# A change to a kernel

A Trainium2 kernel in raw Bass. Each change is traced through the code before it is run; then its result is given, and at the end why.

## The inputs

The reference program's inputs, by name, type and shape:

~~~text
x: float32 [128, 128, 128]
adj: int32 [128, 128, 128]
nodemask: float32 [128, 128]
L0_gnn_W: float32 [128, 128]
L0_gnn_a: float32 [32]
L1_gnn_W: float32 [128, 128]
L1_gnn_a: float32 [256, 1]
L2_gnn_W_fwd: float32 [128, 128]
L2_gnn_W_bwd: float32 [128, 128]
L2_gnn_W_loop: float32 [128, 128]
L2_gnn_Wg_fwd: float32 [128, 128]
L2_gnn_Wg_bwd: float32 [128, 128]
L2_gnn_Wg_loop: float32 [128, 128]
L2_gnn_b_fwd: float32 [39, 128]
L2_gnn_b_bwd: float32 [39, 128]
L2_gnn_b_loop: float32 [1, 128]
L2_gnn_bg_fwd: float32 [39, 128]
L2_gnn_bg_bwd: float32 [39, 128]
L2_gnn_bg_loop: float32 [1, 128]
L3_gnn_Wq: float32 [4, 128, 32]
L3_gnn_Wk: float32 [4, 128, 32]
L3_gnn_Wv: float32 [4, 128, 32]
L3_gnn_Wo: float32 [128, 128]
L3_gnn_bo: float32 [128]
~~~

## The kernel

This version passes the check below. Parts that the changes do not touch are left out, as marked.

~~~python
import math
import concourse.bass as bass
from concourse import mybir
from contextlib import ExitStack
F32 = mybir.dt.float32
BF16 = mybir.dt.bfloat16
I32 = mybir.dt.int32
ALU = mybir.AluOpType
ACT = mybir.ActivationFunctionType
AX_X = mybir.AxisListType.X
B = 128
N = 128
D = 128
EPS = 1e-5
NG = 4
T = B // NG
RING = 4
BANK = 512
LOOP0, LOOP1 = 2, 30
def need(eng, sem, value):
    if isinstance(value, int) and value <= 0:
        return
    eng.wait_ge(sem, value)
# ... lines 24 to 32 left out
def known(t):
    return isinstance(t, int)
def constants(nc, tsb, sem, sb, pb, c, k):
    k["ident"] = sb("ident", [N, N], F32)
# ... lines 37 to 58 left out
    if True:
# ... lines 60 to 72 left out
        loaded, cast, zeroed, made, mult = (sem(f"const_{n}") for n in ("loaded", "cast", "zeroed", "made", "mult"))
        summed, root = sem("const_summed"), sem("const_root")
        rowed = sem("const_rowed")
        loads = [(k["ident"], c["ident"]), (k["w0"], c["w0"]), (w0t, c["w0t"]), (w1, c["w1"]), (k["w1t"], c["w1t"]),
# ... lines 77 to 79 left out
        rows = 0
        with nc.Block() as block:
# ... lines 82 to 94 left out
            def _(dve):
# ... lines 96 to 103 left out
                for n, p in zip(("pick1", "pick2"), picks):
                    nc.vector.tensor_copy(k[n][:, :, :], p[:, :].rearrange("p (r o) -> p r o", o=1).to_broadcast([N, 4, N]))
                dve.wait_ge(loaded, 16 * len(loads))
                nc.vector.tensor_copy(k["identb"][:, :], k["ident"][:, :])
# ... lines 108 to 131 left out
                nc.vector.tensor_copy(k["wa1rep"][:, :], pb[0][:, 16:17].to_broadcast([D, N]))
# ... lines 133 to 139 left out
            @block.scalar
            def _(act):
                act.wait_ge(summed, 1)
                nc.scalar.activation(k["ebound"][:, :], pb[1][:, 0:2], ACT.Sqrt, scale=1.01 * D).then_inc(root, 1)
            @block.tensor
            def _(pe):
                pe.wait_ge(loaded, 16 * len(loads))
                pe.wait_ge(made, 1)
                nc.tensor.matmul(pb[0][:, 0:16], w0t[:, :], a0blk[:, :, :].rearrange("p e h -> p (e h)"), start=True, stop=True)
                nc.tensor.matmul(pb[0][:, 16:18], w1[:, :], a1c[:, :], start=True, stop=True)
# ... lines 150 to 161 stand in the diff
    xt = sb("xt0", [D, RING, NG, N], F32)
    adj = sb("adj0", [N, RING, NG, N], BF16)
    es = sb("es0", [N, RING, 66], F32)
    one = sb("one0", [N, 1], F32)
    parts = sb("parts0", [N, 2, 8, 32], BF16)
    rest = sb("rest0", [N, 8, 8], F32)
    top = sb("top0", [N, 2], F32)
    top1 = sb("top10", [1, 2], F32)
    rows = sb("rows0", [N, RING, 3 * N + 8], BF16)
# ... lines 171 to 181 stand in the diff
    with nc.Block() as block:
        @block.sync
        def _(sp):
            def load_xt(n, slot):
                need(sp, s["w"], n - 3)
                sp.dma_start(xt[:, slot, :, :], xt_dgn[:, bass.ds(n * NG, NG), :]).then_inc(xt_in[slot], 16)
            def load_x(n, slot):
                need(sp, s["y_out"], n - 3)
                sp.dma_start(xr[:, slot, :, :], x_ngd[:, bass.ds(n * NG, NG), :]).then_inc(x_in[slot], 16)
            for n in range(RING):
# ... lines 192 to 203 left out
        def _(pool):
            def load_adj(n, slot):
                need(pool, s["p"], NG * (n - 3))
                pool.dma_start(adj[:, slot, :, :], adjt[:, bass.ds(n * NG, NG), :]).then_inc(adj_in[slot], 16)
            def split(n, slot):
                e = es[:, slot, 0:64].rearrange("p (a r) -> p a r", r=8)
                c = parts[:, slot % 2]
                need(pool, s["es"], n + 1)
                need(pool, s["rt"], n - 1)
                nc.gpsimd.tensor_tensor(c[:, :, 0:8], e, one[:, :].rearrange("p (a r) -> p a r", a=1).to_broadcast([N, 8, 8]), ALU.mult).then_inc(s["hi"], 1)
                need(pool, s["hi"], n + 1)
                nc.gpsimd.tensor_tensor(rest[:, :, :], e, c[:, :, 0:8], ALU.subtract).then_inc(s["rest"], 1)
            def split_low(n, slot):
                c = parts[:, slot % 2]
                need(pool, s["rest"], n + 1)
                nc.gpsimd.tensor_tensor(c[:, :, 8:16], rest[:, :, :], one[:, :].rearrange("p (a r) -> p a r", a=1).to_broadcast([N, 8, 8]), ALU.mult).then_inc(s["mid"], 1)
# ... lines 220 to 226 stand in the diff
            for n in range(2):
                load_adj(n, n)
            nc.gpsimd.memset(one[:, :], 1.0)
            nc.gpsimd.memset(parts[:, :, :, 24:32], 0.0).then_inc(s["set"], 1)
            for n in range(3):
                split(n, n)
                split_low(n, n)
            def step(t, slot, lap):
                a2, a3, c0 = (slot + 2) % RING, (slot + 3) % RING, (slot - 1) % RING
                in2 = not known(t) or t + 2 < T
                in3 = not known(t) or t + 3 < T
                if in3:
                    split(t + 3, a3)
                if not known(t) or t >= 1:
                    residual(t - 1, c0, lap - (1 if slot == 0 else 0))
# ... lines 242 to 248 left out
        def _(act):
            def copy_e(n, slot):
                need(act, s["e"], n + 1)
                nc.scalar.copy(es[:, slot, :], E[:, 0:66]).then_inc(s["es"], 1)
            def bases(n, slot):
                need(act, s["es"], n + 3)
                need(act, s["q"], NG * (n - 1))
                sh = es[:, (slot + 2) % RING, 64:66]
                nc.scalar.activation(yv[:, slot % 2, :, hd].rearrange("p (a h) -> p a h", h=4),
                                     es[:, slot, 0:64].rearrange("p (a k h) -> p a k h", k=2, h=4)[:, :, 1, :], ACT.Exp,
                                     bias=sh[:, 1:2], scale=0.2).then_inc(s["b"], 1)
                nc.scalar.activation(floor[:, slot % 2:slot % 2 + 1], sh[:, 0:1], ACT.Exp).then_inc(s["floor"], 1)
            def evac_rows(n, slot):
                need(act, s["rt"], n + 1)
                nc.scalar.copy(rows[:, slot, 0:3 * N], E[:, 128:128 + 3 * N]).then_inc(s["rows"], 1)
# ... lines 264 to 269 stand in the diff
            copy_e(2, 2)
            bases(0, 0)
            exps(0, 0, 0)
            evac_rows(1, 1)
# ... lines 274 to 279 stand in the diff
                exps(t, 2, slot)
# ... lines 281 to 289 stand in the diff
                need(dve, s["es"], n + 1)
                nc.vector.reduce_max(top[:, slot % 2:slot % 2 + 1], es[:, slot, 0:64], AX_X).then_inc(s["top"], 1)
            def top_all(n, slot):
                need(dve, s["rows"], n + 1)
                nc.vector.reduce_max(top1[0:1, slot % 2:slot % 2 + 1], rows[0:1, slot, 2 * N:3 * N + 1], AX_X).then_inc(s["top1"], 1)
            def values(n, slot):
                need(dve, s["w"], n + 1)
                need(dve, s["b"], n + 1)
                y = yv[:, slot % 2]
                nc.vector.tensor_tensor(y[:, :, 0:hd], W[:, :].rearrange("p (r d) -> p r d", d=hd), y[:, :, hd:w].to_broadcast([N, NG * H, hd]),
                                        ALU.mult).then_inc(s["y"], 1)
            def weights(n, g, slot, lap):
                if g == 0:
                    need(dve, adj_in[slot], 16 * (lap + 1))
                    need(dve, s["floor"], n + 1)
                need(dve, s["ex"], NG * n + g + 1)
                need(dve, s["q"], NG * n + g - 1)
# ... lines 307 to 322 stand in the diff
                for g in range(NG):
                    at = n * NG + g
                    nc.vector.bn_stats(stats[:, bass.ds(at, 1), :].rearrange("p o d -> p (o d)"),
                                       yres[:, bass.ds(at, 1), :].rearrange("p o d -> p (o d)"))
# ... lines 327 to 334 stand in the diff
                    top_all(n, n)
            values(0, 0)
            def step(t, slot, lap):
# ... lines 338 to 344 stand in the diff
                weights(t, 2, slot, lap)
                if not known(t) or t + 2 < T:
# ... lines 347 to 357 stand in the diff
        def _(pe):
            def e_columns(n, slot, lap):
                need(pe, s["es"], n)
                need(pe, s["rows"], n - 1)
                if not known(n) or n < T:
                    need(pe, xt_in[slot], 16 * (lap + 1))
                    for g in range(NG):
                        ins = nc.tensor.matmul(e_ps[:, g * 16:(g + 1) * 16], xt[:, slot, g, :], k["wa0p"][:, :], start=True, stop=True,
                                               skip_group_check=True)
                if not known(n) or n >= 2:
                    need(pe, s["top1"], n - 1)
                    for a, weight in enumerate((weight_16, weight_02)):
                        ins = nc.tensor.matmul(b_col[:, a:a + 1], weight[:, :], top1[0:1, slot % 2:slot % 2 + 1], start=True, stop=True,
                                               skip_group_check=True)
                ins.then_inc(s["e"], 1)
            def e_rows(n, slot):
                need(pe, s["lo"], n + 1)
                need(pe, s["top"], n + 1)
                need(pe, s["es"], n + 2)
                for a in range(2):
                    nc.tensor.matmul(r_ps[:, a * N:(a + 1) * N], parts[:, slot % 2, 4 * a:4 * a + 4, :].rearrange("p a r -> p (a r)"),
                                     k["identb"][:, :], start=True, stop=True, skip_group_check=True)
                nc.tensor.matmul(b_row, top[:, slot % 2:slot % 2 + 1], k["ident"][:, :], start=True, stop=True,
                                 skip_group_check=True).then_inc(s["rt"], 1)
            def hidden(n, slot):
                need(pe, s["y"], n)
                for g in range(NG):
                    ins = nc.tensor.matmul(W[:, g * D:(g + 1) * D], xt[:, slot, g, :], k["w0"][:, :], start=True, stop=True)
                ins.then_inc(s["w"], 1)
            def scores(n, g, slot):
                kk = NG * n + g
                if g == 0:
                    need(pe, s["rows"], n + 1)
                need(pe, s["p"], kk - 1)
                at = [slice(32 * (2 * (g % 2) + half), 32 * (2 * (g % 2) + half) + 32) for half in range(2)]
                for half in range(2):
                    nc.tensor.matmul(S[g % 2][:, half * BANK:(half + 1) * BANK], rows[at[half], slot, g // 2 * N:(g // 2 + 1) * N],
                                     k["pick2"][at[half], :, :].rearrange("p h n -> p (h n)"), start=True, stop=False, skip_group_check=True)
                for h in range(4):
                    for half in range(2):
                        c = half * BANK + h * N
                        ins = nc.tensor.matmul(S[g % 2][:, c:c + N], k["pick1"][at[half], h, :], rows[at[half], slot, g // 2 * N:(g // 2 + 1) * N],
                                               start=False, stop=(h == 3), skip_group_check=True)
                ins.then_inc(s["s"], 1)
# ... lines 402 to 414 stand in the diff
            e_rows(0, 0)
            e_columns(2, 2, 0)
            hidden(0, 0)
            scores(0, 0, 0)
            scores(0, 1, 0)
            e_rows(1, 1)
            def step(t, slot, lap):
                a1, a2, a3, c0 = (slot + 1) % RING, (slot + 2) % RING, (slot + 3) % RING, (slot - 1) % RING
                in1 = not known(t) or t + 1 < T
                if not known(t) or t >= 1:
                    attend(t - 1, 3, c0)
                scores(t, 2, slot)
# ... lines 427 to 432 stand in the diff
                    e_rows(t + 2, a2)
# ... lines 434 to 444 stand in the diff
    v = sb(f"sv{L}", [N, B], F32)
    me, ve, mo, vo = (stats[:, :, n] for n in (1, 2, 4, 5))
    with nc.Block() as block:
        @block.vector
        def _(dve):
            nc.vector.tensor_tensor(mean[:, :], me, mo, ALU.add).then_inc(s["link"], 1)
            nc.vector.tensor_tensor(d[:, :], me, mo, ALU.subtract).then_inc(s["link"], 1)
            nc.vector.tensor_tensor(v[:, :], ve, vo, ALU.add).then_inc(s["link"], 1)
            dve.wait_ge(s["link"], 3)
# ... lines 454 to 459 left out
            nc.vector.reciprocal(rstd[:, :], v[:, :]).then_inc(s["link"], 1)
# ... lines 461 to 467 left out
def normalized(nc, dve, s, xr, yres, mean, rstd, n, slot):
    for g in range(NG):
        at = n * NG + g
        ins = nc.vector.tensor_scalar(xr[:, slot, g, :], yres[:, bass.ds(at, 1), :].rearrange("p o d -> p (o d)"),
                                      mean[:, bass.ds(at, 1)], rstd[:, bass.ds(at, 1)], ALU.subtract, ALU.mult)
    ins.then_inc(s["ln"], 1)
def single(nc, sb, sem, pb, k, yres, stats, mean, rstd, nmr, dmin, adjt):
    w, R8 = D + 1, 8
    XT, AB = pb[0], [pb[1], pb[6]]
    WE, Q = (pb.pair(b).rearrange("p (g f) -> p g f", g=NG)[:, :, 0:w] for b in (2, 4))
    xt = sb("xt1", [D, 2, NG * N], F32)
# ... lines 479 to 481 left out
    yv = sb("yv1", [N, 2, NG, w], F32)
    pp = sb("pp1", [N, 2, NG * N], F32)
    rec = sb("rec1", [N, 2, NG], F32)
    oo = sb("oo1", [N, 2, NG * D], F32)
    ee = sb("ee1", [N, 2, NG * D], F32)
    s = {n: sem(f"l1_{n}") for n in "ln xt_tr xt ab a we bc y p q rec dmin o e z y_out".split()}
    adj_in = [sem(f"l1_adj_in{r}") for r in range(R8)]
    end = 26
    def flat(at):
        return yres[:, bass.ds(at, 1), :].rearrange("p o d -> p (o d)")
    with nc.Block() as block:
        @block.gpsimd
        def _(pool):
            def load_adj(n, slot):
                need(pool, s["p"], n - 3)
                pool.dma_start(adj[:, slot, :, :], adjt[:, bass.ds(n * NG, NG), :]).then_inc(adj_in[slot], 16)
            def residual(n, slot):
                need(pool, s["z"], n + 1)
                nc.gpsimd.tensor_tensor(yres[:, bass.ds(n * NG, NG), :], oo[:, slot % 2].rearrange("p (g d) -> p g d", g=NG), xr[:, slot],
                                        ALU.add).then_inc(s["y_out"], 1)
            for n in range(3):
                load_adj(n, n)
            def step(t, slot, lap):
# ... lines 505 to 511 left out
        def _(act):
            def normalize(n, slot):
                need(act, s["y_out"], n - 5)
                for g in range(NG):
                    at = n * NG + g
                    ins = nc.scalar.activation(xr[:, slot, g, :], flat(at), ACT.Identity, bias=nmr[:, bass.ds(at, 1)], scale=rstd[:, bass.ds(at, 1)])
                ins.then_inc(s["ln"], 1)
            def evac_xt(n, slot):
                need(act, s["xt_tr"], n + 1)
                need(act, s["we"], n - 1)
                nc.scalar.copy(xt[:, slot % 2, :], XT[:, :]).then_inc(s["xt"], 1)
# ... lines 523 to 525 left out
            def column_exp(n, slot):
# ... lines 527 to 530 left out
                nc.scalar.activation(yv[:, slot % 2, :, D], e2, ACT.Exp, bias=k["mneg"][:, :]).then_inc(s["bc"], 1)
            def elu(n, slot):
                need(act, s["o"], n + 1)
                nc.scalar.activation(ee[:, slot % 2, :], oo[:, slot % 2, :], ACT.Exp, bias=k["minusone"][:, :]).then_inc(s["e"], 1)
# ... lines 535 to 545 left out
            def step(t, slot, lap):
# ... lines 547 to 559 left out
        def _(dve):
            def values(n, slot):
                need(dve, s["bc"], n + 1)
                y = yv[:, slot % 2]
                nc.vector.scalar_tensor_tensor(y[:, :, 0:D], WE[:, :, 0:D], 1.0, y[:, :, D:w].to_broadcast([N, NG, D]),
                                               ALU.add, ALU.mult).then_inc(s["y"], 1)
            def weights(n, slot, lap):
                need(dve, s["a"], n + 1)
                need(dve, adj_in[slot], 16 * (lap + 1))
                need(dve, s["q"], n - 1)
                for g in range(NG):
                    ins = nc.vector.scalar_tensor_tensor(pp[:, slot % 2, g * N:(g + 1) * N], AB[slot % 2][:, g * N:(g + 1) * N],
                                                         cc[:, slot % 2, g:g + 1], adj[:, slot, g, :], ALU.max, ALU.mult)
                ins.then_inc(s["p"], 1)
            def denominators(n, slot):
                need(dve, s["q"], n + 1)
                den = Q[:, :, D]
                nc.vector.reciprocal(rec[:, slot % 2], den).then_inc(s["rec"], 1)
                need(dve, s["dmin"], n)
                nc.vector.tensor_tensor(dmin[:, 0:NG], dmin[:, 0:NG], den, ALU.min).then_inc(s["dmin"], 1)
            def divide(n, slot):
                need(dve, s["rec"], n + 1)
                need(dve, s["y_out"], n - 1)
                nc.vector.tensor_tensor(oo[:, slot % 2, :].rearrange("p (g d) -> p g d", d=D), Q[:, :, 0:D],
                                        rec[:, slot % 2].rearrange("p (g o) -> p g o", o=1).to_broadcast([N, NG, D]),
                                        ALU.mult).then_inc(s["o"], 1)
            def elu(n, slot):
                need(dve, s["e"], n + 1)
                o = oo[:, slot % 2, :]
                nc.vector.scalar_tensor_tensor(o, ee[:, slot % 2, :], 1.0, o, ALU.min, ALU.max).then_inc(s["z"], 1)
            def statistics(n, slot):
                need(dve, s["y_out"], n + 1)
                for g in range(NG):
                    at = n * NG + g
                    nc.vector.bn_stats(stats[:, bass.ds(at, 1), :].rearrange("p o d -> p (o d)"), flat(at))
            values(0, 0)
            weights(0, 0, 0)
            def step(t, slot, lap):
                if not known(t) or t + 1 < T:
                    values(t + 1, (slot + 1) % R8)
                    weights(t + 1, (slot + 1) % R8, lap + (slot + 1) // R8)
# ... lines 601 to 605 left out
                divide(t, slot)
# ... lines 607 to 611 left out
        def _(pe):
            def transpose_x(n, slot):
                need(pe, s["ln"], n + 1)
                need(pe, s["xt"], n)
                for g in range(NG):
                    ins = nc.tensor.transpose(XT[:, g * N:(g + 1) * N], xr[:, slot, g, :], k["ident"][:, :])
                ins.then_inc(s["xt_tr"], 1)
            def expand(n, slot):
# ... lines 620 to 624 left out
                for g in range(NG):
                    ins = nc.tensor.matmul(WE[:, g, :], xt[:, slot % 2, g * N:(g + 1) * N], k["w1e"][:, :], start=True, stop=True,
                                           skip_group_check=True)
                ins.then_inc(s["we"], 1)
            def attend(n, slot):
# ... lines 630 to 632 left out
                for g in range(NG):
                    ins = nc.tensor.matmul(Q[:, g, :], pp[:, slot % 2, g * N:(g + 1) * N], yv[:, slot % 2, g, :],
# ... lines 635 to 648 left out
def relational(nc, sb, sem, pb, k, yres, stats, mean, rstd, adjbad, adj_mgn):
    PT, HG, O = pb[0], [pb.pair(1), pb.pair(3)], [pb[5], pb[6]]
    xr = sb("x2", [N, RING, NG, D], F32)
    xt = sb("xt2", [D, 2, NG, N], F32)
# ... lines 653 to 656 left out
    vp = [sb(f"v{p}2", [N, 2, NG, D], BF16) for p in ("hi", "mid", "lo")]
    sq = sb("sq2", [N, NG * N], BF16)
    s = {n: sem(f"l2_{n}") for n in "ln xt_tr xt hg tanh v vhi vrest vmid vlo o y_out y1 check".split()}
    adj_in = [sem(f"l2_adj_in{r}") for r in range(RING)]
    y1 = sb("y12", [N, NG, D], F32)
    with nc.Block() as block:
        @block.gpsimd
        def _(pool):
            def load_adj(n, slot):
                need(pool, s["o"], n - 3)
                need(pool, s["check"], n - 3)
                pool.dma_start(adj[:, slot, :, :], adj_mgn[:, bass.ds(n * NG, NG), :]).then_inc(adj_in[slot], 16)
            def rest(n, slot):
# ... lines 670 to 673 left out
            def low(n, slot):
# ... lines 675 to 689 left out
        def _(act):
            def evac_xt(n, slot):
                need(act, s["xt_tr"], n + 1)
                need(act, s["hg"], n - 1)
                nc.scalar.copy(xt[:, slot % 2].rearrange("p g n -> p (g n)"), PT[:, :]).then_inc(s["xt"], 1)
# ... lines 695 to 699 left out
            def high(n, slot):
                need(act, s["v"], n + 1)
                need(act, s["o"], n - 1)
                nc.scalar.copy(vp[0][:, slot % 2], vv[:, slot % 2]).then_inc(s["vhi"], 1)
            def mid(n, slot):
                need(act, s["vrest"], n + 1)
                nc.scalar.copy(vp[1][:, slot % 2], vrest[:, slot % 2]).then_inc(s["vmid"], 1)
            def check(n, slot, lap):
                need(act, adj_in[slot], 16 * (lap + 1))
                need(act, s["check"], n)
                nc.scalar.activation(sq[:, :], adj[:, slot].rearrange("p g n -> p (g n)"), ACT.Square, bias=k["minushalf"][:, :],
                                     accum_out=adjbad[:, bass.ds(n, 1)]).then_inc(s["check"], 1)
# ... lines 712 to 729 left out
        def _(dve):
# ... lines 731 to 739 left out
            def finish(n, slot):
                need(dve, s["o"], n + 1)
                nc.vector.scalar_tensor_tensor(yres[:, bass.ds(n * NG, NG), :], O[slot % 2].rearrange("p (g d) -> p g d", g=NG), 0.0,
                                               xr[:, slot, :, :], ALU.max, ALU.add).then_inc(s["y_out"], 1)
# ... lines 744 to 770 left out
                    ins = nc.tensor.transpose(PT[:, g * N:(g + 1) * N], xr[:, slot, g, :], k["ident"][:, :])
# ... lines 772 to 799 left out
def heads(nc, sb, sem, pb, k, yres, stats, mean, rstd, rsum, adjt):
    H, E = 4, 32
    SCALE = E ** -0.5
    LN40 = 40.0 * math.log(2.0)
    S = [pb[h] for h in range(H)]
    XV, QO, KD, WF = pb[4], pb[5], pb[6], pb[7]
    xr = sb("x3", [N, RING, NG, D], F32)
    xt = sb("xt3", [D, 2, NG * N], F32)
# ... lines 808 to 817 left out
    pp = sb("pp3", [N, 2, H, NG * N], F32)
# ... lines 819 to 824 left out
    rec = sb("rec3", [D, 2, NG * N], F32)
    on = sb("on3", [D, 2, NG * N], F32)
    s = {n: sem(f"l3_{n}") for n in ("set ln xt_tr xt q qt kk kt v va q2 k2 f fm frow f1 fall nb nota s p o den log rec on "
                                     "w y_out").split()}
    adj_in = [sem(f"l3_adj_in{r}") for r in range(RING)]
    with nc.Block() as block:
        @block.gpsimd
        def _(pool):
            def load_adj(n, slot):
                need(pool, s["nota"], n - 3)
                pool.dma_start(adj[:, slot, :].rearrange("p (g n) -> p g n", g=NG),
                               adjt[:, bass.ds(n * NG, NG), :]).then_inc(adj_in[slot], 16)
# ... lines 837 to 851 left out
        def _(act):
            def evac_xt(n, slot):
                need(act, s["xt_tr"], n + 1)
                need(act, s["v"], n - 1)
                nc.scalar.copy(xt[:, slot % 2, :], XV[:, :]).then_inc(s["xt"], 1)
            def evac_q(n, slot):
# ... lines 858 to 860 left out
                nc.scalar.copy(qt[:, slot % 2, :], QO[:, :]).then_inc(s["qt"], 1)
# ... lines 862 to 868 left out
            def reciprocals(n, slot):
# ... lines 870 to 874 left out
                nc.scalar.activation(rec[:, slot % 2, :], lden[:, :], ACT.Exp, scale=-1.0, bias=shift[:, :],
                                     accum_out=rsum[:, bass.ds(n, 1)]).then_inc(s["rec"], 1)
# ... lines 877 to 880 left out
            act.wait_ge(s["set"], 1)
# ... lines 882 to 893 left out
        def _(dve):
# ... lines 895 to 911 left out
            def bound(n, slot):
                need(dve, s["f"], n + 1)
                need(dve, s["frow"], n - 1)
                nc.vector.reduce_max(fm[:, slot % 2:slot % 2 + 1], WF[:, :], AX_X).then_inc(s["fm"], 1)
            def bound_max(n, slot):
                need(dve, s["frow"], n + 1)
                need(dve, s["fall"], n - 1)
                nc.vector.reduce_max(f1[0:1, slot % 2:slot % 2 + 1], frow, AX_X).then_inc(s["f1"], 1)
# ... lines 920 to 923 left out
            def divide(n, slot):
                need(dve, s["o"], n + 1)
                need(dve, s["rec"], n + 1)
                need(dve, s["w"], n - 1)
                nc.vector.tensor_tensor(on[:, slot % 2, :], QO[:, :], rec[:, slot % 2, :], ALU.mult).then_inc(s["on"], 1)
            def finish(n, slot):
                need(dve, s["w"], n + 1)
                nc.vector.tensor_tensor(yres[:, bass.ds(n * NG, NG), :], WF[:, :].rearrange("p (g d) -> p g d", g=NG),
                                        xr[:, slot, :, :], ALU.add).then_inc(s["y_out"], 1)
# ... lines 933 to 940 left out
            nc.vector.tensor_scalar(far[:, :], k["ident"][:, :], -2.0 ** 100, None, ALU.mult)
            nc.vector.memset(shift[:, :], LN40)
            nc.vector.memset(onesh[:, :], 1.0).then_inc(s["set"], 1)
# ... lines 944 to 947 left out
            def step(t, slot, lap):
                a1, a3, c0 = (slot + 1) % RING, (slot + 3) % RING, (slot - 1) % RING
# ... lines 950 to 973 left out
        def _(pe):
# ... lines 975 to 979 left out
                    ins = nc.tensor.transpose(XV[:, g * N:(g + 1) * N], xr[:, slot, g, :], k["ident"][:, :])
# ... lines 981 to 1000 left out
            def bound_row(n, slot):
                need(pe, s["fm"], n + 1)
                nc.tensor.matmul(frow, fm[:, slot % 2:slot % 2 + 1], k["ident"][:, :], start=True, stop=True).then_inc(s["frow"], 1)
# ... lines 1004 to 1006 left out
            def scores(n, slot):
# ... lines 1008 to 1013 left out
                for g in range(NG):
                    c = slice(g * N, (g + 1) * N)
                    for h in range(H):
                        r = slice(h * E, (h + 1) * E)
                        ins = nc.tensor.matmul(S[h][:, c], kt[r, slot % 2, c], qt[r, slot % 2, c], start=False, stop=(g == NG - 1),
                                               skip_group_check=True)
# ... lines 1020 to 1029 left out
            def denominators(n, slot):
                need(pe, s["kt"], min(n + 2, T) if known(n) else n + 2)
                for h in range(H):
                    ins = nc.tensor.matmul(KD[h * E:(h + 1) * E, :], onesh[:, :], pp[:, slot % 2, h, :], start=True, stop=True,
                                           skip_group_check=True)
                ins.then_inc(s["den"], 1)
# ... lines 1036 to 1051 left out
            pe.wait_ge(s["set"], 1)
            def step(t, slot, lap):
                a1, a2, c0 = (slot + 1) % RING, (slot + 2) % RING, (slot - 1) % RING
# ... lines 1055 to 1074 left out
def write_out(nc, sb, sem, yres, mean, rstd, out_ngd):
    xo = sb("xo", [N, RING, NG, D], F32)
    s = {n: sem(f"out_{n}") for n in ("ln",)}
    out_done = [sem(f"out_done{r}") for r in range(RING)]
    with nc.Block() as block:
# ... lines 1080 to 1088 left out
        def _(sp):
            with sp.Fori(0, T // RING) as i:
                for r in range(RING):
                    sp.wait_ge(s["ln"], i * RING + r + 1)
                    sp.dma_start(out_ngd[:, bass.ds((i * RING + r) * NG, NG), :], xo[:, r, :, :]).then_inc(out_done[r], 16)
            for r in range(RING):
                sp.wait_ge(out_done[r], 16 * (T // RING))
class General:
    def __init__(self, nc, sb, pb, k, c, out_ngd):
        self.nc, self.pb, self.k, self.c, self.out = nc, pb, k, c, out_ngd
# ... lines 1099 to 1103 left out
        self.xt = sb("g_xt", [D, N], F32)
# ... lines 1105 to 1123 left out
    def sems(self, sem, stage):
        self.own, self.operands, self.product, self.arguments, self.activated, self.loaded, self.stored = (
            sem(f"{stage}_{n}") for n in "own operands product arguments activated loaded stored".split())
        self.counts = dict.fromkeys(("own", "product", "activated"), 0)
    def link(self, ins):
        self.counts["own"] += 1
        ins.then_inc(self.own, 1)
        self.nc.vector.wait_ge(self.own, self.counts["own"])
# ... lines 1132 to 1139 left out
    def prepare(self, nc, tsb, sem):
        k, c = self.k, self.c
        self.sems(sem, "prepare")
# ... lines 1143 to 1170 left out
    def dve_softmax(self, dve, scores, slope, scale):
# ... lines 1172 to 1177 left out
        self.link(nc.vector.reduce_max(sm[:, 0:1], e[:, :], AX_X))
        self.by_act(nc.vector.tensor_scalar(e[:, :], e[:, :], sm[:, 0:1], None, ALU.subtract))
        self.link(nc.vector.tensor_tensor(e2[:, :], e2[:, :], self.mask[:, :], ALU.mult))
        self.link(nc.vector.reduce_sum(sm[:, 1:2], e2[:, :], AX_X))
        self.link(nc.vector.reciprocal(sm[:, 2:3], sm[:, 1:2]))
        self.by_pe(nc.vector.tensor_scalar(e2[:, :], e2[:, :], sm[:, 2:3], None, ALU.mult))
        self.by_pe(nc.vector.tensor_copy(self.pt[:, :], self.pb[2][:, 0:N]))
    def dve_norm(self, dve):
# ... lines 1186 to 1189 left out
        self.link(nc.vector.reciprocal(self.small[:, 2:3], bn[:, 7:8]))
# ... lines 1191 to 1199 left out
    def pe_softmax(self, pe, values, out):
        nc = self.nc
        self.pe_take(pe)
        self.pe_give(nc.tensor.transpose(self.pb[2][:, 0:N], self.e2[:, :], self.k["ident"][:, :]))
        self.pe_take(pe)
        self.pe_give(nc.tensor.matmul(out, self.pt[:, :], values, start=True, stop=True))
    def pe_transpose(self, pe, src):
        self.pe_take(pe)
        self.pe_give(self.nc.tensor.transpose(self.pb[0][:, 0:N], src[:, :], self.k["ident"][:, :]))
# ... lines 1209 to 1217 left out
    def front(self, nc, tsb, sem, g):
        k, c, pb = self.k, self.c, self.pb
        self.sems(sem, "front")
        self.taken = self.acted = 0
        layers = ((8, 16, 0, k["w0"]), (1, 128, 16, k["w1t"]))
        with nc.Block() as block:
            @block.sync
            def _(sp):
                for dst, src in ((self.adji, c["adj"]), (self.adjti, c["adjt"]), (self.x, c["x"]), (self.xt, c["xt"])):
                    sp.dma_start(dst[:, :], src[:, bass.ds(g, 1), :].rearrange("p o n -> p (o n)")).then_inc(self.loaded, 16)
            @block.vector
            def _(dve):
# ... lines 1230 to 1233 left out
                for H, hd, at, _ in layers:
                    if H == 1:
# ... lines 1236 to 1238 left out
                    for h in range(H):
                        self.by_pe(nc.vector.tensor_copy(self.wh[:, :], pb[1][:, 0:D]) if h == 0 else
                                   nc.vector.tensor_copy(self.y[:, (h - 1) * hd:h * hd], pb[3][:, 0:hd]))
                        self.dve_softmax(dve, pb[0][:, 0:N], 0.2, 1.0)
                    self.link(nc.vector.tensor_copy(self.y[:, (H - 1) * hd:H * hd], pb[3][:, 0:hd]))
                    if H == 1:
# ... lines 1245 to 1257 left out
            def _(act):
                for H, hd, at, _ in layers:
                    for h in range(H):
                        self.act_softmax(act)
                    if H == 1:
# ... lines 1263 to 1267 left out
            def _(pe):
                for H, hd, at, wm in layers:
                    self.pe_take(pe)
                    self.pe_give(nc.tensor.matmul(pb[1][:, 0:D], self.xt[:, :], wm[:, :], start=True, stop=True))
                    for h in range(H):
                        self.pe_take(pe)
                        nc.tensor.matmul(pb[0][:, 0:N], self.xt[:, :], self.wide[:, at + h, :], start=True, stop=False)
                        self.pe_give(nc.tensor.matmul(pb[0][:, 0:N], self.wide[:, at + H + h, :], self.xt[:, :], start=False, stop=True))
                        self.pe_softmax(pe, self.wh[:, h * hd:(h + 1) * hd], pb[3][:, 0:hd])
                    self.pe_transpose(pe, self.x)
                self.pe_take(pe)
                nc.tensor.matmul(pb[3][:, 0:2 * D], k["ones96"][:, :], k["bias2"][:, :], start=True, stop=False, skip_group_check=True)
                nc.tensor.matmul(pb[3][:, 0:2 * D], self.xt[:, :], k["w2"][:, :], start=False, stop=True, skip_group_check=True)
# ... lines 1281 to 1283 left out
                self.pe_give(nc.tensor.matmul(pb[4][:, 0:D], self.onehot[:, 0, :], self.val[:, 1, 0:D], start=True, stop=False,
                                              skip_group_check=True))
    def relation(self, nc, tsb, sem, r):
        pb = self.pb
        self.sems(sem, "relation")
        with nc.Block() as block:
            @block.vector
            def _(dve):
                nc.vector.tensor_scalar(self.onehot[:, 0, :], self.adjtf[:, :], self.rels[:, bass.ds(r, 1)], None, ALU.is_equal)
                nc.vector.tensor_scalar(self.onehot[:, 1, :], self.adjf[:, :], self.rels[:, bass.ds(r, 1)], None, ALU.is_equal)
# ... lines 1294 to 1303 left out
            def _(pe):
                nc.tensor.matmul(pb[5][:, :], self.k["onesf"][0:1, :], self.brows[0:1, bass.ds(r * (4 * D), 4 * D)],
                                 start=True, stop=True).then_inc(self.product, 1)
                pe.wait_ge(self.operands, 1)
                for e in range(2):
                    nc.tensor.matmul(pb[4][:, 0:D], self.onehot[:, e, :], self.val[:, e, 0:D], start=False, stop=False,
                                     skip_group_check=True)
    def back(self, nc, tsb, sem, g):
        k, pb = self.k, self.pb
        self.sems(sem, "back")
        self.taken = self.acted = 0
        H, E = 4, 32
        with nc.Block() as block:
            @block.vector
            def _(dve):
# ... lines 1319 to 1325 left out
                for h in range(H):
                    self.by_pe(nc.vector.tensor_copy(self.wh[:, :], pb[1][:, 2 * N:3 * N]) if h == 0 else
                               nc.vector.tensor_copy(self.y[:, (h - 1) * E:h * E], pb[3][:, 0:E]))
                    self.dve_softmax(dve, pb[0][:, 0:N], None, E ** -0.5)
                self.by_pe(nc.vector.tensor_copy(self.y[:, (H - 1) * E:H * E], pb[3][:, 0:E]))
# ... lines 1331 to 1334 left out
            def _(act):
                self.act_norm(act)
                for h in range(H):
# ... lines 1338 to 1340 left out
            def _(pe):
# ... lines 1342 to 1346 left out
                for h in range(H):
                    r = slice(h * E, (h + 1) * E)
                    self.pe_take(pe)
                    self.pe_give(nc.tensor.matmul(pb[0][:, 0:N], self.qt[r, :], self.kt[r, :], start=True, stop=True))
                    self.pe_softmax(pe, self.wh[:, r], pb[3][:, 0:E])
                self.pe_transpose(pe, self.y)
                self.pe_take(pe)
                nc.tensor.matmul(pb[3][:, 0:D], k["ones96"][:, :], k["bias3"][:, :], start=True, stop=False, skip_group_check=True)
                self.pe_give(nc.tensor.matmul(pb[3][:, 0:D], self.xt[:, :], k["w3ot"][:, :], start=False, stop=True, skip_group_check=True))
                self.pe_transpose(pe, self.x)
            @block.sync
            def _(sp):
# ... lines 1359 to 1367 stand in the diff
        def _(dve):
# ... lines 1369 to 1391 stand in the diff
            pe.wait_ge(s["col"], 1)
            nc.tensor.matmul(pb[0][0:1, 0:1], col[:, 0:1], k["onescol"][:, :], start=True, stop=True).then_inc(s["row"], 1)
class Banks:
    def __init__(self, ctx, nc):
        self.all = ctx.enter_context(nc.psum_tensor("banks", [N, 8 * BANK], F32))
    def __getitem__(self, n):
        return self.all[:, n * BANK:(n + 1) * BANK]
    def pair(self, n):
        return self.all[:, n * BANK:(n + 2) * BANK]
def build(nc, c, out_ngd):
    with ExitStack() as ctx:
        def sb(name, shape, dt):
            return ctx.enter_context(nc.sbuf_tensor(name, shape, dt))
        pb = Banks(ctx, nc)
        flag = sb("flag", [1, 1], I32)
        stats = sb("stats", [N, B, 6], F32)
        mean = sb("mean", [N, B], F32)
        rstd = sb("rstd", [N, B], F32)
        nmr = sb("nmr", [N, B], F32)
# ... lines 1411 to 1416 stand in the diff
            def sem(name):
                sems.append(nc.alloc_semaphore(name=name))
                return sems[-1]
            with ExitStack() as own:
                f(nc, lambda name, shape, dt: own.enter_context(nc.sbuf_tensor(name, shape, dt)), sem, *args)
            nc.clear_and_free_semaphores(sems)
            nc.all_engine_barrier()
# ... lines 1424 to 1430 stand in the diff
        phase(relational, pb, k, yres, stats, mean, rstd, adjbad, c["adj"])
        phase(row_statistics, 2, stats, mean, rstd)
# ... lines 1433 to 1439 stand in the diff
            nc.all_engine_barrier()
            general = General(nc, sb, pb, k, c, out_ngd)
            phase(general.prepare)
            with nc.Fori(0, B) as g:
                phase(general.front, g)
                with nc.Fori(0, 39) as r:
                    phase(general.relation, r)
                phase(general.back, g)
def kernel(**inputs):
# ... lines 1449 to 1453 left out
    lay = {
# ... lines 1455 to 1457 left out
        "adjt": i["adj"].transpose(2, 0, 1),
# ... lines 1459 to 1469 left out
        "ident": np.eye(N, dtype=np.float32),
# ... lines 1471 to 1483 left out
~~~

## The check

Each version is built for the chip and then run in the instruction-level simulator with its race detector on. The run must end, and the outputs must be finite and agree with the reference within bounds. A version can fail by a data race, a semaphore race, a deadlock, NaN or inf, wrong values, a read of memory that it has not written, or a refusal by the build. The simulator fills memory that was never written with NaN and refuses most reads of bytes that still belong to an earlier tile.

## Change 1, to the kernel above

~~~diff
--- before.py
+++ after.py
@@ -150,12 +150,12 @@
                 nc.tensor.matmul(pb[0][:, D:2 * D], wl[:, :], wgt[:, :], start=True, stop=True).then_inc(mult, 1)
                 pe.wait_ge(made, 8)
                 nc.tensor.matmul(pb[1][:, 0:2], ones[:, :], wsq[:, :], start=True, stop=True).then_inc(summed, 1)
-def multi(nc, sb, sem, pb, k, yres, stats, dmin, x_ngd, xt_dgn, adjt):
+def multi(nc, sb, sem, pb, k, yres, stats, dmin, rall, x_ngd, xt_dgn, adjt):
     H, hd = 8, D // 8
     w = hd + 1
     S = [pb.pair(0), pb.pair(2)]
-    Q = pb.pair(4).rearrange("p (b f) -> p b f", b=2)[:, :, 0:2 * H * w].rearrange("p b (r w) -> p b r w", w=w)
-    W, E = pb[6], pb[7]
+    O, X, W, E = pb[4], pb[5], pb[6], pb[7]
+    q_ps = X[:, :].rearrange("p (r w) -> p r w", w=32)
     e_ps, b_col = E[:, 0:64], E[:, 64:66]
     r_ps, b_row = E[:, 128:128 + 2 * N], E[0:1, 128 + 2 * N:128 + 3 * N]
     xr = sb("x0", [N, RING, NG, D], F32)
@@ -171,11 +171,11 @@
     floor = sb("floor0", [N, 2], F32)
     yv = sb("yv0", [N, 2, NG * H, w], F32)
     pp = sb("pp0", [N, 2, H, N], F32)
-    rec = sb("rec0", [N, 2, 2, 2 * H], F32)
+    ot = sb("ot0", [N, 2, BANK], F32)
     oo = sb("oo0", [N, 2, NG * D], F32)
     weight_16 = sb("w160", [1, N], F32)
     weight_02 = sb("w020", [1, N], F32)
-    names = "set e es hi rest mid lo top rt top1 floor b rows w y s ex p q rec dmin o y_out".split()
+    names = "set e es hi rest mid lo top rt top1 floor b rows w y s ex p q ot tr rec o y_out".split()
     s = {n: sem(f"l0_{n}") for n in names}
     xt_in, x_in, adj_in = ([sem(f"l0_{n}{r}") for r in range(RING)] for n in ("xt_in", "x_in", "adj_in"))
     end = 26
@@ -220,7 +220,7 @@
                 need(pool, s["mid"], n + 1)
                 nc.gpsimd.tensor_tensor(c[:, :, 16:24], rest[:, :, :], c[:, :, 8:16], ALU.subtract).then_inc(s["lo"], 1)
             def residual(n, slot, lap):
-                need(pool, s["o"], n + 1)
+                need(pool, s["o"], 2 * n + 2)
                 need(pool, x_in[slot], 16 * (lap + 1))
                 nc.gpsimd.tensor_tensor(yres[:, bass.ds(n * NG, NG), :], oo[:, slot % 2].rearrange("p (g d) -> p g d", g=NG), xr[:, slot],
                                         ALU.add).then_inc(s["y_out"], 1)
@@ -264,6 +264,10 @@
             def exps(n, g, slot):
                 need(act, s["s"], NG * n + g + 1)
                 nc.scalar.activation(S[g % 2][:, :], S[g % 2][:, :], ACT.Exp, bias=es[:, (slot + 2) % RING, 64:65], scale=0.8).then_inc(s["ex"], 1)
+            def evac_sums(n, a):
+                need(act, s["q"], NG * n + 2 * a + 2)
+                need(act, s["tr"], 2 * n + a - 1)
+                nc.scalar.copy(ot[:, a, :], O[:, :]).then_inc(s["ot"], 1)
             copy_e(0, 0)
             copy_e(1, 1)
             evac_rows(0, 0)
@@ -274,6 +278,8 @@
             def step(t, slot, lap):
                 a1, a2, a3 = (slot + 1) % RING, (slot + 2) % RING, (slot + 3) % RING
                 exps(t, 1, slot)
+                if not known(t) or t >= 1:
+                    evac_sums(t - 1, 1)
                 if not known(t) or t + 1 < T:
                     copy_e(t + 3, a3)
                     bases(t + 1, a1)
@@ -281,9 +287,11 @@
                 exps(t, 3, slot)
                 if not known(t) or t + 2 < T:
                     evac_rows(t + 2, a2)
+                evac_sums(t, 0)
                 if not known(t) or t + 1 < T:
                     exps(t + 1, 0, a1)
             steps(act, step, end)
+            evac_sums(T - 1, 1)
         @block.vector
         def _(dve):
             def top_lanes(n, slot):
@@ -307,16 +315,13 @@
                 nc.vector.scalar_tensor_tensor(pp[:, g % 2], S[g % 2][:, :].rearrange("p (h n) -> p h n", n=N),
                                                floor[:, slot % 2:slot % 2 + 1], adj[:, slot, g:g + 1, :].to_broadcast([N, H, N]),
                                                ALU.max, ALU.mult).then_inc(s["p"], 1)
-            def divide(n, slot):
-                need(dve, s["q"], NG * n + NG)
-                den = Q[:, :, :, hd]
-                nc.vector.reciprocal(rec[:, slot % 2], den).then_inc(s["rec"], 1)
-                need(dve, s["dmin"], n + 1)
-                low = dmin[:, :].rearrange("p (b r) -> p b r", b=2)
-                nc.vector.tensor_tensor(low, low, den, ALU.min).then_inc(s["dmin"], 1)
-                need(dve, s["rec"], n + 1)
-                nc.vector.tensor_tensor(oo[:, slot % 2].rearrange("p (b r d) -> p b r d", b=2, d=hd), Q[:, :, :, 0:hd],
-                                        rec[:, slot % 2].rearrange("p b (r o) -> p b r o", o=1).to_broadcast([N, 2, 2 * H, hd]),
+            def divide(n, slot, a):
+                need(dve, s["tr"], 2 * n + a + 1)
+                rec = rall[:, bass.ds(n * 2 + a, 1), :]
+                nc.vector.reciprocal(rec, q_ps[:, :, hd].rearrange("p (o r) -> p o r", o=1)).then_inc(s["rec"], 1)
+                need(dve, s["rec"], 2 * n + a + 1)
+                nc.vector.tensor_tensor(oo[:, slot % 2, a * 2 * D:(a + 1) * 2 * D].rearrange("p (r d) -> p r d", d=hd), q_ps[:, :, 0:hd],
+                                        rec.rearrange("p o (r w) -> p (o r) w", w=1).to_broadcast([N, 2 * H, hd]),
                                         ALU.mult).then_inc(s["o"], 1)
             def statistics(n, slot):
                 need(dve, s["y_out"], n + 1)
@@ -327,8 +332,9 @@
             nc.vector.memset(weight_16[:, :], -1.6)
             nc.vector.memset(weight_02[:, :], -0.2)
             nc.vector.memset(rows[:, :, 3 * N:3 * N + 8], 0.0)
+            nc.vector.memset(O[:, :], 0.0)
             nc.vector.memset(E[:, :], 0.0).then_inc(s["set"], 1)
-            nc.vector.memset(dmin[:, :], 1.0).then_inc(s["dmin"], 1)
+            nc.vector.memset(dmin[:, :], 1.0)
             for n in range(3):
                 top_lanes(n, n)
                 if n < 2:
@@ -338,7 +344,7 @@
                 a1, a2, a3, c0, c1 = (slot + 1) % RING, (slot + 2) % RING, (slot + 3) % RING, (slot - 1) % RING, (slot - 2) % RING
                 weights(t, 0, slot, lap)
                 if not known(t) or t >= 1:
-                    divide(t - 1, c0)
+                    divide(t - 1, c0, 1)
                 weights(t, 1, slot, lap)
                 if not known(t) or t + 1 < T:
                     values(t + 1, a1)
@@ -347,11 +353,12 @@
                     top_all(t + 2, a2)
                 if not known(t) or t + 3 < T:
                     top_lanes(t + 3, a3)
+                divide(t, slot, 0)
                 weights(t, 3, slot, lap)
                 if not known(t) or t >= 2:
                     statistics(t - 2, c1)
             steps(dve, step, end)
-            divide(T - 1, (T - 1) % RING)
+            divide(T - 1, (T - 1) % RING, 1)
             statistics(T - 2, (T - 2) % RING)
             statistics(T - 1, (T - 1) % RING)
         @block.tensor
@@ -402,13 +409,21 @@
             def attend(n, g, slot):
                 if g == 0:
                     need(pe, s["y"], n + 1)
-                    need(pe, s["o"], n)
+                if g % 2 == 0:
+                    need(pe, s["ot"], 2 * n + g // 2)
                 need(pe, s["p"], NG * n + g + 1)
-                p = pp[:, g % 2]
-                for h in range(H):
-                    ins = nc.tensor.matmul(Q[:, g // 2, (g % 2) * H + h, :], p[:, h, :], yv[:, slot % 2, g * H + h, :], start=True, stop=True,
-                                           skip_group_check=True)
+                for half in range(2):
+                    c = (2 * (g % 2) + half) * N
+                    for h in range(4):
+                        ins = nc.tensor.matmul(O[32 * h:32 * h + w, c:c + N], yv[:, slot % 2, g * H + 4 * half + h, :], pp[:, g % 2, 4 * half + h, :],
+                                               start=True, stop=True, skip_group_check=True)
                 ins.then_inc(s["q"], 1)
+            def turn(n, a):
+                need(pe, s["ot"], 2 * n + a + 1)
+                need(pe, s["o"], 2 * n + a)
+                for c in range(4):
+                    ins = nc.tensor.transpose(X[:, c * N:(c + 1) * N], ot[:, a, c * N:(c + 1) * N], k["ident"][:, :])
+                ins.then_inc(s["tr"], 1)
             pe.wait_ge(s["set"], 2)
             e_columns(0, 0, 0)
             e_columns(1, 1, 0)
@@ -427,6 +442,8 @@
                 if in1:
                     e_columns(t + 3, a3, lap + (slot + 3) // RING)
                     hidden(t + 1, a1)
+                if not known(t) or t >= 1:
+                    turn(t - 1, 1)
                 attend(t, 0, slot)
                 scores(t, 3, slot)
                 if not known(t) or t + 2 < T:
@@ -434,11 +451,13 @@
                 attend(t, 1, slot)
                 if in1:
                     scores(t + 1, 0, a1)
+                turn(t, 0)
                 attend(t, 2, slot)
                 if in1:
                     scores(t + 1, 1, a1)
             steps(pe, step, end)
             attend(T - 1, 3, (T - 1) % RING)
+            turn(T - 1, 1)
 def row_statistics(nc, sb, sem, L, stats, mean, rstd, nmr=None):
     s = {n: sem(f"st{L}_{n}") for n in ("var", "root", "link")}
     d = sb(f"sd{L}", [N, B], F32)
@@ -1359,9 +1378,9 @@
                 sp.wait_ge(self.operands, 3 * H + 5)
                 sp.dma_start(self.out[:, bass.ds(g, 1), :].rearrange("p o d -> p (o d)"), self.x[:, :]).then_inc(self.stored, 16)
                 sp.wait_ge(self.stored, 16)
-def verdict(nc, sb, sem, pb, k, dmin, adjbad, rsum, flag):
+def verdict(nc, sb, sem, pb, k, dmin, adjbad, rsum, rall, flag):
     s = {n: sem(f"flag_{n}") for n in ("own", "col", "row")}
-    col = sb("flag_col", [N, 9], F32)
+    col = sb("flag_col", [N, 11], F32)
     row = sb("flag_row", [1, 1], F32)
     with nc.Block() as block:
         @block.vector
@@ -1369,23 +1388,26 @@
             nc.vector.tensor_reduce(col[:, 0:1], dmin[:, :], AX_X, ALU.min).then_inc(s["own"], 1)
             nc.vector.reduce_max(col[:, 1:2], adjbad[:, :], AX_X).then_inc(s["own"], 1)
             nc.vector.reduce_max(col[:, 2:3], rsum[:, :], AX_X).then_inc(s["own"], 1)
+            nc.vector.reduce_max(col[:, 9:10], rall[:, :, :].rearrange("p a r -> p (a r)"), AX_X).then_inc(s["own"], 1)
             nc.vector.reduce_sum(col[:, 6:7], k["ebound"][:, :], AX_X).then_inc(s["own"], 1)
-            dve.wait_ge(s["own"], 4)
+            dve.wait_ge(s["own"], 5)
             nc.vector.tensor_scalar(col[:, 3:4], col[:, 0:1], 1e-28, None, ALU.is_ge).then_inc(s["own"], 1)
             nc.vector.tensor_scalar(col[:, 4:5], col[:, 1:2], NG * N / 4, None, ALU.is_le).then_inc(s["own"], 1)
             nc.vector.tensor_scalar(col[:, 5:6], col[:, 2:3], 1e28, None, ALU.is_le).then_inc(s["own"], 1)
             nc.vector.tensor_scalar(col[:, 7:8], col[:, 6:7], 100.0, None, ALU.is_le).then_inc(s["own"], 1)
             nc.vector.tensor_scalar(col[:, 8:9], k["ebound"][:, 1:2], 42.0, None, ALU.is_le).then_inc(s["own"], 1)
-            dve.wait_ge(s["own"], 9)
+            nc.vector.tensor_scalar(col[:, 10:11], col[:, 9:10], 1e28, None, ALU.is_le).then_inc(s["own"], 1)
+            dve.wait_ge(s["own"], 11)
             nc.vector.tensor_tensor(col[:, 0:1], col[:, 3:4], col[:, 4:5], ALU.mult).then_inc(s["own"], 1)
             nc.vector.tensor_tensor(col[:, 1:2], col[:, 7:8], col[:, 8:9], ALU.mult).then_inc(s["own"], 1)
-            dve.wait_ge(s["own"], 11)
-            nc.vector.tensor_tensor(col[:, 0:1], col[:, 0:1], col[:, 5:6], ALU.mult).then_inc(s["own"], 1)
-            dve.wait_ge(s["own"], 12)
-            nc.vector.tensor_tensor(col[:, 0:1], col[:, 0:1], col[:, 1:2], ALU.mult).then_inc(s["col"], 1)
+            nc.vector.tensor_tensor(col[:, 2:3], col[:, 5:6], col[:, 10:11], ALU.mult).then_inc(s["own"], 1)
+            dve.wait_ge(s["own"], 14)
+            nc.vector.tensor_tensor(col[:, 0:1], col[:, 0:1], col[:, 1:2], ALU.mult).then_inc(s["own"], 1)
+            dve.wait_ge(s["own"], 15)
+            nc.vector.tensor_tensor(col[:, 0:1], col[:, 0:1], col[:, 2:3], ALU.mult).then_inc(s["col"], 1)
             dve.wait_ge(s["row"], 1)
             nc.vector.tensor_copy(row[:, :], pb[0][0:1, 0:1]).then_inc(s["own"], 1)
-            dve.wait_ge(s["own"], 13)
+            dve.wait_ge(s["own"], 16)
             nc.vector.tensor_scalar(flag[:, :], row[:, :], float(N), None, ALU.is_lt)
         @block.tensor
         def _(pe):
@@ -1411,6 +1433,7 @@
         dmin = sb("dmin", [N, 32], F32)
         adjbad = sb("adjbad", [N, T], F32)
         rsum = sb("rsum", [N, T], F32)
+        rall = sb("rall", [N, 2 * T, 16], F32)
         k = {}
         def phase(f, *args):
             sems = []
@@ -1424,7 +1447,7 @@
         phase(constants, sb, pb, c, k)
         fast = ExitStack()
         yres = fast.enter_context(nc.sbuf_tensor("yres", [N, B, D], F32))
-        phase(multi, pb, k, yres, stats, dmin, c["x"], c["xt"], c["adjt"])
+        phase(multi, pb, k, yres, stats, dmin, rall, c["x"], c["xt"], c["adjt"])
         phase(row_statistics, 0, stats, mean, rstd, nmr)
         phase(single, pb, k, yres, stats, mean, rstd, nmr, dmin, c["adjt"])
         phase(row_statistics, 1, stats, mean, rstd)
@@ -1433,7 +1456,7 @@
         phase(heads, pb, k, yres, stats, mean, rstd, rsum, c["adjt"])
         phase(row_statistics, 3, stats, mean, rstd)
         phase(write_out, yres, mean, rstd, out_ngd)
-        phase(verdict, pb, k, dmin, adjbad, rsum, flag)
+        phase(verdict, pb, k, dmin, adjbad, rsum, rall, flag)
         fast.close()
         some = nc.values_load(flag[0:1, 0:1], min_val=0, max_val=1)
         with nc.If(some > 0):
~~~

### Trace

1. Hunks in order.
   - Signature gains `rall`. PSUM bank 4 becomes `O` and bank 5 becomes `X`, viewed as `q_ps`.
   - `rec` goes and `ot` [N,2,512] comes. The names drop `dmin` and add `ot`, `tr`.
   - Pool: `residual` waits `o` at 2n+2.
   - ACT: `evac_sums` is added, placed in steps and in the tail.
   - DVE: `divide(n, slot, a)` now works on halves, `O` gets a memset, and `divide(t, slot, 0)` stands in step t before `weights(t, 3)`.
   - PE: `attend` writes `O` by column tiles, and `turn` transposes `ot` into `X`.
   - `verdict`: `col` grows to 11 columns, with new counts and a `rall` maximum.
   - `build`: `rall` [N,64,16].

2. Shapes. D=128 and H=8 give hd=16, w=17. `attend` has stationary [128,17] and moving [128,128], so its output is 17x128 at partitions 0, 32, 64 or 96. Column c is (2*(g%2)+half)*128, and the largest span ends at 512, one bank. After the transpose, column c*128+32h+j holds head 4*half+h, and r = c*4+h = 8*(g%2)+head. `q_ps` with w=32 gives 16 groups, and its element 16 is the denominator. The mapping agrees with `oo[..., a*2*D:(a+1)*2*D]`, which has 256 columns.

3. Are rows 17 to 31 of each quadrant ever unwritten when ACT copies all of `O`? `nc.vector.memset(O[:, :], 0.0)` precedes the `E` memset that increments `set`, and PE waits `set` at 2. The matmuls leave those rows' data alone. The PSUM page of the Trainium skill says a start clears bits, not data, and that disjoint column tiles may share a bank. All operands use full K=128, so no two row tiles meet in `O`. Zeros enter the transpose, so no NaN comes in.

4. Handshake on `O`. `evac_sums(n,a)` waits `q` at 4n+2a+2: for (0,0) 2, (0,1) 4, (5,0) 22, (31,1) 128. `attend` with even g waits `ot` at 2n+g/2: (0,0) 0, (0,2) 1, (5,0) 10, (31,2) 63. Each is exactly the previous evacuation. `ot[:, a]` is reused once `tr` reaches 2n+a-1, which is turn(n-1,a). Bank 4 is never read by ACT while PE writes it.

5. Handshake on `X`. `turn(n,a)` waits `o` at 2n+a, the previous divide, and `ot` at 2n+a+1. `divide` waits `tr` at 2n+a+1, then `rec` at the same count. The `rall` index 2n+a reaches 63 of 64. All rows are written before `verdict` reads them, in a later phase.

6. Can the new order deadlock? In step t, `turn(t-1,1)` needs `evac_sums(t-1,1)`. That stands behind `exps(t,1)`, whose scores were issued in step t-1, and it needs attend(t-1,3), which is earlier on PE. `turn(t,0)` needs `evac_sums(t,0)`, behind `exps(t,3)` and `evac_rows(t+2)`. Both feeders, `scores(t,3)` and `e_rows(t+2)`, come earlier on PE. `divide(t,0)` waits for that turn, and the intervening `scores(t+1,0)` needs `p` 4t+3, given by `weights(t,2)` before it. No cycle appears.

7. `verdict` counts: 5 reductions, six comparisons make 11, three products make 14, one makes 15, and the row copy makes 16. The waits 5, 11, 14, 15, 16 match. The plain `dmin` memset has no reader inside this phase that the diff shows, and the barrier closes it.

8. `oo` has two slots. Who orders a divide's write after the residual two steps earlier? Before the change, `divide(t-1)` ran in step t, after `statistics(t-3)` at the end of step t-1 had waited `y_out` at t-2. That count is residual(t-3), the earlier user of the same slot, so this closed the hazard. `divide(t-1,1)` keeps that place and stays covered.

9. `divide(t, slot, 0)` is one step earlier relative to its n. It overwrites columns 0 to 255 of `oo[:, t%2]`, which residual(t-2) reads, so `y_out` at t-1 is required. DVE has last waited in `statistics(t-3)`, which gives only t-2. `statistics(t-2)` comes after `weights(t,3)`, too late. `divide` itself has no `y_out` wait.

10. Does another chain close it? In the middle, say t=10, PE passes `e_rows(12)`, which waits `lo` at 13, before `turn(10,0)`. Pool's chain for split 12 belongs to Pool step 9, which also holds residual(8). Where `split_low` stands in it is in left-out lines. If it follows the residual, a route by Pool queue order may exist. The GPSIMD page of the Trainium skill warns that consecutive Pool instructions are no barrier between cores, so that route is not a strong one.

11. At the end that route is absent. For t=30, `if not known(t) or t + 2 < T` skips `e_rows(32)`. The last `lo` wait is 32, for `e_rows(31)` in step 29, fed by Pool step 28, which holds residual(27). residual(28) is in Pool step 29. `divide(30,0)` writes `oo[:, 0, 0:256]`, which residual(28) reads, and needs `y_out` 29. Its wait is `tr` 61, from turn(30,0), which waits `ot` 61 and `o` 60.

12. Remaining routes at t=30. `statistics(27)` gives 28. The adjacency of weights(30) comes from a load two steps ahead, in Pool step 28 by the prologue's two loads. SP's last `load_x(31)` waits `y_out` 28. ACT waits only `s`, `q`, `tr`, `es`, `e`, `rt`. None reaches 29. For t=31 the same holds with residual(29): `y_out` 30 is needed and `statistics(28)` gives 29. In time the residual likely ends far earlier, yet no semaphore orders the pair.

13. Space grows by about 4 KiB of `ot` and 4 KiB of `rall`, less 256 bytes. The total cannot be formed from the printed lines. F32 operands on PE, ACT and DVE are legal in these memories.

14. Weighing: arithmetic, counts, banks and progress all hold. The write of `oo` by `divide(30,0)` and `divide(31,0)` against Pool's `residual` read is unordered on every schedule, whatever the values come out as. The race detector is expected to report that pair. The remaining doubt is whether the simulated timing hides it or a left-out wait covers it.

Verdict before the run: it fails with a data race (chance of passing: 19 in 100).

### Result

The version failed with a data race.

~~~text
RaceCondition: Single-core race (core 0)
WRITE(oo0) without proper synchronization with prior op READ(oo0) which is Pool instruction #198, but this WRITE is only synchronized with Pool instructions through #196.
Prior Instruction I-519 :  PL TensorTensor wait:S[l0_x_in0]>=128 out=[dt.float32@yres_set+14336:[[16384, 128], [1, 512]]] in=[dt.float32@oo0_set:[[1024, 128], [1, 512]], dt.float32@x0_set:[[2048, 128], [1, 512]]] op=AluOpType.add  update:S[l0_y_out]++1
Current Instruction I-1619 : DVE TensorTensor wait:S[l0_rec]>=61 out=[dt.float32@oo0_set:[[1024, 128], [1, 256]]] in=[dt.float32@banks_set+2560:[[4096, 128], [32, 16], [1, 16]], dt.float32@rall_set+960:[[1024, 128], [1, 16], [0, 16]]] op=AluOpType.mult  update:S[l0_o]++1
~~~

## Trying a fix

Steps 9, 11 and 12 found this. The WRITE, with `l0_rec` at 61, is `divide(30, slot, 0)`. The READ, Pool #198, is `residual(28)`, since `yres` starts at 14336 = 28 * 512. The #196 bound is also Pool's. The multiply needs `y_out` at n - 1.

~~~diff
--- before.py
+++ after.py
@@ -321,4 +321,5 @@
                 nc.vector.reciprocal(rec, q_ps[:, :, hd].rearrange("p (o r) -> p o r", o=1)).then_inc(s["rec"], 1)
                 need(dve, s["rec"], 2 * n + a + 1)
+                need(dve, s["y_out"], n - 1)
                 nc.vector.tensor_tensor(oo[:, slot % 2, a * 2 * D:(a + 1) * 2 * D].rearrange("p (r d) -> p r d", d=hd), q_ps[:, :, 0:hd],
                                         rec.rearrange("p o (r w) -> p (o r) w", w=1).to_broadcast([N, 2 * H, hd]),
~~~

The wait makes `residual(n - 2)` finish before either half rewrites its `oo` slot, so n = 30 and 31 are both covered. It should not deadlock: `residual(t-2)` stands in Pool step t-1 and needs `o` at 2t-2, which `divide(t-2, 1)` gives in DVE step t-1. No space is added. Left-out lines and the later phases, which the first fault may have kept from running, are the remaining doubt. Chance of passing: 88 in 100.

The patched version passed the check.

The run confirms that a wait for `y_out` at n - 1 before the multiply clears the reported pair and progress holds; the patched version was not run on a chip. It cures the fault. For half 1 the wait repeats what `statistics` already gave, so it adds no order. The new half-0 multiply gives up overlap with `residual(n - 2)`, which shares its slot. A wait just ahead of `divide(t, slot, 0)` would also serve.

## Why change 1 failed

The architecture page of the Trainium skill decides the case: engines run in parallel and synchronise only through semaphores, and unsynchronised access to the same memory is a real hazard. Before the change the whole divide ran a step later, behind the `y_out` wait in `statistics`. On a chip `residual(28)` could therefore read, in columns 0 to 255 of its slot, what `divide(30,0)` had already written; no run shows how often.

The trace in hindsight. Steps 8, 9 and 11 decided it, and they hold. Step 10 left a possible `lo` route for middle trips open on left-out Pool lines, and step 12's placement of the adjacency load of weights(30) in Pool step 28 rests on them too. Step 10 is wrong to call that route weak: the warning it uses concerns a Pool instruction that reads what another core has just written, whereas `lo` rises only when all eight cores have completed their share of a later instruction, and each core takes its instructions in order. So if `split_low` follows the residual, the route orders the read. The result settles that at t=30 no route covers the read, and a first report there fits step 10's route for earlier trips. The other pair named, `divide(31,0)` against `residual(29)`, was not reported; in the patched version the divide's own wait asks for `y_out` at 30 there. The doubt in step 14 about a hidden wait is settled.

To carry over. When a split puts half of a double-buffered write earlier in a software-pipelined loop, recount which earlier wait on that queue covered the buffer's previous reader, and test the last trips, where skipped stages remove indirect ordering.
